# A change to a kernel

A Trainium2 kernel in raw Bass. Each change is traced through the code before it is run; then its result is given, and at the end why.

## The inputs

From the reference program:

~~~python
kernel_name = 'mk_adaln_ffn_d2_seqx_r8_21e392'
~~~

The reference program's inputs, by name, type and shape:

~~~text
x: float32 [128, 32, 512]
cond_128: float32 [128, 128]
fside_S_0: float32 [32]
L0_cond_weight: float32 [32, 8, 9]
L0_cond_c_weight: float32 [32, 128]
L0_ffn_W_base: float32 [512, 512]
L0_ffn_b_base: float32 [512]
L0_ffn_W_router: float32 [8, 512]
L0_ffn_A: float32 [8, 16, 512]
L0_ffn_B: float32 [8, 512, 16]
L1_cond_W0: float32 [128, 128]
L1_cond_b0: float32 [128]
L1_cond_W1: float32 [128, 128]
L1_cond_b1: float32 [128]
L1_cond_W2: float32 [128, 8]
L1_cond_b2: float32 [8]
L1_cond_weight: float32 [8, 32, 32, 1]
L1_cond_bias_k: float32 [8, 32]
L1_ffn_W_base: float32 [512, 512]
L1_ffn_b_base: float32 [512]
L1_ffn_W_router: float32 [8, 512]
L1_ffn_A: float32 [8, 16, 512]
L1_ffn_B: float32 [8, 512, 16]
~~~

## The kernel

This version passes the check below. Lines that stand in the diff are not repeated here, as marked.

~~~python
# ... lines 1 to 3 stand in the diff
F32 = mybir.dt.float32
F32R = mybir.dt.float32r
U32 = mybir.dt.uint32
ALU = mybir.AluOpType
ACT = mybir.ActivationFunctionType
AX = mybir.AxisListType
P = 128
N, C, D = 128, 32, 512
# ... lines 12 to 29 stand in the diff
        def sb(name, shape, dt=F32):
            return ctx.enter_context(nc.sbuf_tensor(name, shape, dt))
        def bank(name):
# ... lines 33 to 40 stand in the diff
        base_raw1 = sb("base_raw1", [P, KT, D])
        base_raws = [base_raw, base_raw1]
        base_w = [sb(f"base_w{y}", [P, 2, KT, D], F32R) for y in range(2)]
# ... lines 44 to 74 stand in the diff
        mix_part = [sb(f"mix_part{p}", [P, P], F32R) for p in range(2)]
        y1 = sb("y1", [P, D])
        yT = [[sb(f"yT{y}_{p}", [P, KT, P], F32R) for p in range(2)] for y in range(2)]
        res = sb("res", [P, D])
        ar_lo = [sb(f"ar_lo{y}", [P, AR]) for y in range(2)]
        ar = [sb(f"ar{y}", [P, AR]) for y in range(2)]
        top = [sb(f"top{y}", [P, 8]) for y in range(2)]
        top_i = [sb(f"top_i{y}", [P, 8], U32) for y in range(2)]
        top_f = [sb(f"top_f{y}", [P, 2]) for y in range(2)]
        ratio = [sb(f"ratio{y}", [P, 1]) for y in range(2)]
        denom = [sb(f"denom{y}", [P, 1]) for y in range(2)]
        wts = [sb(f"wts{y}", [P, 2]) for y in range(2)]
        gates = [sb(f"gates{y}", [P, 3, E]) for y in range(2)]
        hw = [sb(f"hw{y}", [P, ER]) for y in range(2)]
        hwT = [[sb(f"hwT{y}_{p}", [P, P], F32R) for p in range(2)] for y in range(2)]
        ps_conv, ps_t0, ps_mix, ps_t1 = bank("ps_conv"), bank("ps_t0"), bank("ps_mix"), bank("ps_t1")
        ps_out = [bank("ps_out0"), bank("ps_out1")]
        ps_ar = [bank("ps_ar0"), bank("ps_ar1")]
# ... lines 93 to 106 stand in the diff
        for n in ["ar", "arlo", "top", "ratio", "hw", "hwt", "hwh", "hwl", "yh", "yl", "b", "route"]:
            s[n] = [sem(f"s_{n}{y}") for y in range(2)]
        def need(eng, semaphore, value):
            if isinstance(value, int) and value <= 0:
                return
            eng.wait_ge(semaphore, value)
        def stages(eng, step):
            def at(t):
                step(t, lambda k: 0 <= t + k < TILES)
            for t in range(-1, 3):
                at(t)
            with eng.Fori(3, TILES - 2) as t:
# ... lines 119 to 144 stand in the diff
            sp.dma_start(bias[1][:, :], d["bias1"]).then_inc(l_bias[1], 16)
            def step(t, has):
                if has(0) and has(1):
                    load_tok(t + 1)
                if has(0) and has(2):
                    load_x(t + 2)
                if has(-2):
                    sp.wait_ge(s["out"], t - 1)
                    sp.dma_start(d["out"][t - 2], res[:, :]).then_inc(stored, 16)
            stages(sp, step)
            sp.wait_ge(stored, 16 * TILES)
        @block.tensor
        def _(pe):
            mm = nc.tensor.matmul
            def conv(t):
                if isinstance(t, int) and t == 0:
                    pe.wait_ge(conv_w_hi, 1)
# ... lines 162 to 186 stand in the diff
                       skip_group_check=True)
                pe.wait_ge(s["yl"][y], t + 1)
                for k in range(KT):
                    last = mm(ps_ar[y][:, 0:AR], yT[y][LO][:, k, :], ar_w[y][:, k, HI, :],
                              start=False, stop=(k == KT - 1), skip_group_check=True)
                last.then_inc(s["ar"][y], 1)
            def base_product(y, t, half):
                if half == 0:
                    if isinstance(t, int) and t == 0:
                        pe.wait_ge(w_hi[y], 2)
                        pe.wait_ge(w_lo[y], 2)
                    need(pe, s["x1"] if y == 0 else s["out"], t)
                for k in range(half * KT // 2, (half + 1) * KT // 2):
                    for n, (dp, wp) in enumerate(SPLITS):
                        mm(ps_out[y][:, :], yT[y][dp][:, k, :], base_w[y][:, wp, k, :],
# ... lines 202 to 208 stand in the diff
                    pe.wait_ge(w_lo[y], 3)
                pe.wait_ge(s["hwh"][y], t + 1)
                for n, (dp, wp) in enumerate(SPLITS):
                    if dp == LO:
                        pe.wait_ge(s["hwl"][y], t + 1)
                    last = mm(ps_out[y][:, :], hwT[y][dp][:, :], lb_w[y][:, wp, :],
                              start=False, stop=(n == len(SPLITS) - 1))
                last.then_inc(s["b"][y], 1)
            def mix_product(t):
                need(pe, s["y1"], t)
                for p, q in ((s["x1h"], s["mh"]), (s["x1l"], s["ml"])):
                    pe.wait_ge(p, t + 1)
                    pe.wait_ge(q, t + 1)
                for n, (dp, wp) in enumerate(SPLITS):
# ... lines 223 to 246 stand in the diff
                                  start=True, stop=True)
                    last.then_inc(mixk_mm, 1)
            def step(t, has):
                if has(0):
                    ar_product(0, t)
                if has(-2):
                    b_product(1, t - 2)
                if has(-1):
                    mix_product(t - 1)
# ... lines 256 to 262 stand in the diff
                if has(-1):
# ... lines 264 to 280 stand in the diff
            stages(pe, step)
        @block.scalar
# ... lines 283 to 304 stand in the diff
                act.wait_ge(l_base[y], 16)
# ... lines 306 to 319 stand in the diff
            def second_half(y, t):
                act.wait_ge(s["ar"][y], t + 1)
                need(act, s["hw"][y], t)
                copy(ar_lo[y][:, :], ps_ar[y][:, AR:2 * AR]).then_inc(s["arlo"][y], 1)
            def exp_ratio(y, t):
                act.wait_ge(s["top"][y], t + 1)
                nc.scalar.activation(ratio[y][:, :], top[y][:, 0:1], ACT.Exp, scale=-1.0,
                                     bias=top[y][:, 1:2]).then_inc(s["ratio"][y], 1)
            def turned_hw(y, t):
                act.wait_ge(s["hwt"][y], t + 1)
                need(act, s["b"][y], t)
                copy(hwT[y][HI][:, :], ps_ar[y][:, HWT]).then_inc(s["hwh"][y], 1)
            def step(t, has):
# ... lines 333 to 338 stand in the diff
                    nc.scalar.activation(y1[:, :], ps_mix[:, :], ACT.Identity,
                                         bias=mix_bias[:, bass.ds(t - 1, 1)]).then_inc(s["y1"], 1)
                    act.wait_ge(s["t1"], t)
                    need(act, s["b"][1], t - 1)
                    copy(yT[1][HI][:, :, :].rearrange("p a b -> p (a b)"), ps_t1[:, :]).then_inc(s["yh"][1], 1)
# ... lines 344 to 350 stand in the diff
                if has(-1):
                    second_half(1, t - 1)
                    exp_ratio(1, t - 1)
                if has(0):
                    act.wait_ge(s["x1"], t + 1)
                    need(act, s["mix"], t)
                    copy(x1_part[HI][:, :], x1[:, :]).then_inc(s["x1h"], 1)
                if has(2):
                    split_x(t + 2)
# ... lines 360 to 400 stand in the diff
                v.tensor_copy(att_mT[:, :], ps_t1[0:SPT * E, 0:N]).then_inc(mlp_dve, 1)
# ... lines 402 to 413 stand in the diff
                    dve.wait_ge(s["route"][y], t * LINKS + n)
                dve.wait_ge(s["arlo"][y], t + 1)
                link(v.tensor_tensor(ar[y][:, ER:AR], ps_ar[y][:, ER:AR], ar_lo[y][:, ER:AR], ALU.add))
# ... lines 417 to 422 stand in the diff
                link(v.max_index(top_i[y][:, :], top[y][:, :], ar[y][:, ER:AR]))
                done(3)
                link(v.reciprocal(wts[y][:, 0:1], denom[y][:, :]))
                done(4)
                link(v.tensor_copy(top_f[y][:, :], top_i[y][:, 0:2]))
# ... lines 428 to 438 stand in the diff
                v.tensor_tensor(hw[y][:, :].rearrange("p (e r) -> p e r", e=E),
                                ar[y][:, 0:ER].rearrange("p (e r) -> p e r", e=E),
                                gates[y][:, 2, :].unsqueeze(2).to_broadcast([P, E, R]),
                                ALU.mult).then_inc(s["hw"][y], 1)
# ... lines 443 to 456 stand in the diff
                        yT[1][HI][:, :, :].rearrange("p a b -> p (a b)").bitcast(F32)).then_inc(s["yl"][1], 1)
# ... lines 458 to 489 stand in the diff
                    low_weights(1)
            stages(dve, step)
        @block.gpsimd
        def _(pool):
# ... lines 494 to 500 stand in the diff
                    split_x(0)
                if has(-1):
                    if isinstance(t, int) and t == 1:
                        pool.wait_ge(l_bias[1], 16)
                    need(pool, s["out"], t - 1)
                    pool.wait_ge(s["x1"], t)
                    g.tensor_tensor(x1b[:, :], x1[:, :], bias[1][:, :], ALU.add).then_inc(s["x1b"], 1)
                if has(0):
                    if isinstance(t, int) and t == 0:
                        pool.wait_ge(l_bias[0], 16)
                    pool.wait_ge(tok_loaded, 16 * (t + 1))
                    need(pool, s["x1"], t)
                    g.tensor_tensor(xb[:, :], x_tok[:, :], bias[0][:, :], ALU.add).then_inc(s["xb"], 1)
                    pool.wait_ge(s["mh"], t + 1)
                    g.tensor_tensor(mix_part[LO][:, :],
                                    mix[:, bass.ds(t * SPT, SPT), :].rearrange("p a b -> p (a b)"),
                                    mix_part[HI][:, :].bitcast(F32), ALU.subtract).then_inc(s["ml"], 1)
                    pool.wait_ge(s["x1h"], t + 1)
                    g.tensor_tensor(x1_part[LO][:, :], x1[:, :], x1_part[HI][:, :].bitcast(F32),
                                    ALU.subtract).then_inc(s["x1l"], 1)
                if has(2):
                    split_x(t + 2)
            stages(pool, step)
def kernel(**inputs):
    import numpy as np
    import concourse.bacc as bacc
# ... lines 527 to 545 stand in the diff
    for j in range(SPT):
        kern[j, :, :, j, :] = wk
        bk[j, :, j, :] = i["L1_cond_bias_k"]
    def weights(layer, order):
        wb, a, r, b = (i[f"L{layer}_ffn_{n}"] for n in ("W_base", "A", "W_router", "B"))
        ar = np.concatenate([a.reshape(ER, D).T, r.T], axis=1)
        return {
            f"base{layer}": order(wb.T), f"ar{layer}": order(ar),
            f"lb{layer}": b.transpose(0, 2, 1).reshape(ER, D),
# ... lines 555 to 576 stand in the diff
    d = {k: nc.dram_tensor(f"in_{k}", a.shape, F32, kind="ExternalInput").ap() for k, a in arrays.items()}
    d["out"] = nc.dram_tensor("out", (TILES, P, D), F32, kind="ExternalOutput").ap()
    build(nc, d)
    r = run(nc, [{f"in_{k}": a for k, a in arrays.items()}], core_ids=[0])
    return r.results[0]["out"].reshape(N, C, D)
~~~

## The check

Each version is built for the chip and then run in the instruction-level simulator with its race detector on. The run must end, and the outputs must be finite and agree with the reference within bounds. A version can fail by a data race, a semaphore race, a deadlock, NaN or inf, wrong values, a read of memory that it has not written, or a refusal by the build. The simulator fills memory that was never written with NaN and refuses most reads of bytes that still belong to an earlier tile.

## Change 1, to the kernel above

~~~diff
--- before.py
+++ after.py
@@ -1,3 +1,4 @@
+import numpy as np
 import concourse.bass as bass
 from concourse import mybir
 from contextlib import ExitStack
@@ -12,18 +13,25 @@
 SPT = P // C
 TILES = N // SPT
 TAPS, GROUPS = 9, 4
-PH = 4
+PH = 8
 NB = D // PH
-NBP = NB + 2
-SHIFTS = 3
+NBP = NB + 1
+SHIFTS = 2
+HALVES = 2
+CH = C // HALVES
+HP = P // 2
 KT = D // P
 E, R = 8, 16
 ER = E * R
 AR = ER + E
 SCALING = 2.0
 HI, LO = 0, 1
+PAIRS = [0, 2, 1, 3]
+YH = [4, 1]
 SPLITS = [(HI, HI), (HI, LO), (LO, HI)]
 LINKS = 9
+PACK = {"condT": N, "cw": HALVES * P, "W0": P, "W1": P, "W2": E, "side": HALVES, "b0": 1, "b1": 1,
+        "b2": E, "ident": P, "iota": E, "own": SPT * E}
 def build(nc, d):
     ctx = ExitStack()
     with ctx:
@@ -33,8 +41,8 @@
             return ctx.enter_context(nc.psum_tensor(name, [P, 512], F32))
         def sem(name):
             return ctx.enter_context(nc.semaphore(name))
-        conv_raw = sb("conv_raw", [P, SHIFTS, P])
-        conv_w = sb("conv_w", [P, 2, SHIFTS, P], F32R)
+        conv_raw = sb("conv_raw", [P, HALVES, SHIFTS, P])
+        conv_w = sb("conv_w", [P, 2, HALVES, SHIFTS, P], F32R)
         base_raw = sb("base_raw", [P, KT, D])
         ar_raw = [sb(f"ar_raw{y}", [P, KT, AR]) for y in range(2)]
         lb_raw = [sb(f"lb_raw{y}", [P, D]) for y in range(2)]
@@ -44,31 +52,25 @@
         ar_w = [sb(f"ar_w{y}", [P, KT, 2, AR], F32R) for y in range(2)]
         lb_w = [sb(f"lb_w{y}", [P, 2, D], F32R) for y in range(2)]
         bias = [sb(f"bias{y}", [P, D]) for y in range(2)]
-        ident = sb("ident", [P, P])
-        iota = sb("iota", [P, E])
-        condT = sb("condT", [P, N])
-        cw_sb = sb("cw_sb", [P, P])
-        side_sb = sb("side_sb", [P, 1])
-        conv_bias = sb("conv_bias", [P, N])
-        w01 = sb("w01", [P, 2, P])
-        w2_sb = sb("w2_sb", [P, E])
-        b01 = sb("b01", [P, 2])
-        b2_sb = sb("b2_sb", [P, E])
+        pack = sb("pack", [P, sum(PACK.values())])
+        at = dict(zip(PACK, np.cumsum([0, *PACK.values()])))
+        condT, cw_sb, w0_sb, w1_sb, w2_sb, side_sb, b0_sb, b1_sb, b2_sb, ident, iota, own = (
+            pack[:, int(at[k]):int(at[k]) + n] for k, n in PACK.items())
+        conv_bias = sb("conv_bias", [P, HALVES, N])
         hid = sb("hid", [P, 2, N])
         att = sb("att", [P, 4, E])
         att_s = sb("att_s", [P, 4])
-        own = sb("own", [P, SPT, E])
         att_m = sb("att_m", [P, SPT, E])
         att_mT = sb("att_mT", [SPT * E, N])
         kern_sb = sb("kern_sb", [SPT * E, C, P])
         bk_sb = sb("bk_sb", [SPT * E, P])
         mix = sb("mix", [P, N, C])
         mix_bias = sb("mix_bias", [P, TILES])
-        x_raw = sb("x_raw", [P, SPT, NBP])
-        x_part = [sb(f"x_part{p}", [P, SPT, NBP], F32R) for p in range(2)]
+        x_raw = sb("x_raw", [P, HALVES, SPT, NBP])
+        x_part = [sb(f"x_part{p}", [P, HALVES, SPT, NBP], F32R) for p in range(2)]
         x_tok = sb("x_tok", [P, D])
         xb = sb("xb", [P, D])
-        y0 = sb("y0", [P, SPT, NB])
+        y0 = sb("y0", [P, HALVES, SPT, NB])
         x1 = sb("x1", [P, D])
         x1b = sb("x1b", [P, D])
         x1_part = [sb(f"x1_part{p}", [P, D], F32R) for p in range(2)]
@@ -93,14 +95,15 @@
         HWT = slice(2 * AR, 2 * AR + P)
         l_conv, l_base, l_ar, l_lb, l_bias = sem("l_conv"), [sem("l_base0"), sem("l_base1")], \
             [sem("l_ar0"), sem("l_ar1")], [sem("l_lb0"), sem("l_lb1")], [sem("l_bias0"), sem("l_bias1")]
-        l_const, l_cond, l_mlp, l_kern = sem("l_const"), sem("l_cond"), sem("l_mlp"), sem("l_kern")
+        l_pack, l_kern = sem("l_pack"), sem("l_kern")
         x_loaded, tok_loaded, stored = sem("x_loaded"), sem("tok_loaded"), sem("stored")
         conv_w_hi, conv_w_lo = sem("conv_w_hi"), sem("conv_w_lo")
         w_hi = [sem("w_hi0"), sem("w_hi1")]
         w_lo = [sem("w_lo0"), sem("w_lo1")]
         cb_mm, cb_ready = sem("cb_mm"), sem("cb_ready")
         mlp_mm, mlp_act, mlp_dve = sem("mlp_mm"), sem("mlp_act"), sem("mlp_dve")
-        mixk_mm, mixk_ready, mixb_ready = sem("mixk_mm"), sem("mixk_ready"), sem("mixb_ready")
+        mixk_mm, mixb_ready = sem("mixk_mm"), sem("mixb_ready")
+        mixk_ready = [sem("mixk_ready0"), sem("mixk_ready1")]
         names = ["xh", "xl", "xb", "conv", "y0", "t0", "x1", "x1h", "x1l", "x1b", "mh", "ml",
                  "mix", "y1", "t1", "out"]
         s = {n: sem("s_" + n) for n in names}
@@ -119,26 +122,34 @@
                 step(t, lambda k: True)
             for t in range(TILES - 2, TILES + 2):
                 at(t)
+        def quarter(part, hi, sample):
+            rows, tokens = slice(hi * HP, (hi + 1) * HP), slice(sample * HP, (sample + 1) * HP)
+            return (yT[0][part][rows, :, tokens].rearrange("p k (m o) -> p k m o", o=CH),
+                    ps_t0[tokens, :].rearrange("p (m l o) -> p l m o", m=SPT, l=PH)[:, hi * KT:(hi + 1) * KT])
+        def mixing_group(q):
+            return (mix[:, :, 4 * q:4 * q + 4],
+                    (ps_mix, ps_out[1])[q % 2][:, :].rearrange("p (c n) -> p n c", c=4))
         block = ctx.enter_context(nc.Block())
         @block.sync
         def _(sp):
             def load_x(t):
                 need(sp, s["xh"], t)
                 need(sp, s["xl"], t)
-                sp.dma_start(x_raw[:, :, :], d["x_phase"][t]).then_inc(x_loaded, 16)
+                sp.dma_start(x_raw[:, :, :, :], d["x_phase"][t]).then_inc(x_loaded, 16)
             def load_tok(t):
                 need(sp, s["xb"], t)
                 sp.dma_start(x_tok[:, :], d["x_tok"][t]).then_inc(tok_loaded, 16)
-            sp.dma_start(conv_raw[:, :, :], d["conv_w"]).then_inc(l_conv, 16)
+            sp.dma_start(pack[:, :], d["pack"]).then_inc(l_pack, 16)
+            sp.dma_start(conv_raw[:, :, :, :], d["conv_w"]).then_inc(l_conv, 16)
             load_x(0)
+            sp.dma_start(kern_sb[:, :, :], d["kern"]).then_inc(l_kern, 16)
+            sp.dma_start(bk_sb[:, :], d["bk"]).then_inc(l_kern, 16)
             sp.dma_start(ar_raw[0][:, :, :], d["ar0"]).then_inc(l_ar[0], 16)
             sp.dma_start(base_raws[0][:, :, :], d["base0"]).then_inc(l_base[0], 16)
             sp.dma_start(lb_raw[0][:, :], d["lb0"]).then_inc(l_lb[0], 16)
             sp.dma_start(bias[0][:, :], d["bias0"]).then_inc(l_bias[0], 16)
             load_tok(0)
             load_x(1)
-            sp.dma_start(kern_sb[:, :, :], d["kern"]).then_inc(l_kern, 16)
-            sp.dma_start(bk_sb[:, :], d["bk"]).then_inc(l_kern, 16)
             sp.dma_start(ar_raw[1][:, :, :], d["ar1"]).then_inc(l_ar[1], 16)
             sp.dma_start(base_raws[1][:, :, :], d["base1"]).then_inc(l_base[1], 16)
             sp.dma_start(lb_raw[1][:, :], d["lb1"]).then_inc(l_lb[1], 16)
@@ -162,25 +173,35 @@
                     pe.wait_ge(conv_w_lo, 1)
                 need(pe, s["y0"], t)
                 pe.wait_ge(s["xh"], t + 1)
-                pairs = [(shift, dp, wp) for dp, wp in SPLITS for shift in range(SHIFTS)]
-                for n, (shift, dp, wp) in enumerate(pairs):
-                    if n == 2 * SHIFTS:
-                        pe.wait_ge(s["xl"], t + 1)
-                    last = mm(ps_conv[:, :], conv_w[:, wp, shift, :], x_part[dp][:, :, shift:shift + NB],
-                              start=(n == 0), stop=(n == len(pairs) - 1))
+                for h in range(HALVES):
+                    for n, (dp, wp) in enumerate(SPLITS):
+                        if h == 0 and dp == LO:
+                            pe.wait_ge(s["xl"], t + 1)
+                        for shift in range(SHIFTS):
+                            last = mm(ps_conv[:, h * SPT * NB:(h + 1) * SPT * NB], conv_w[:, wp, h, shift, :],
+                                      x_part[dp][:, h, :, shift:shift + NB], start=(n == 0 and shift == 0),
+                                      stop=(n == len(SPLITS) - 1 and shift == SHIFTS - 1))
                 last.then_inc(s["conv"], 1)
-            def turn(y, src, dst, ready, free, done, t):
-                need(pe, free, t)
-                pe.wait_ge(ready, t + 1)
+            def turn0(t):
+                need(pe, s["yl"][0], t)
+                pe.wait_ge(s["y0"], t + 1)
+                for pair in range(SPT // 2):
+                    for h in range(HALVES):
+                        k = pair * HALVES + h
+                        last = nc.tensor.transpose(ps_t0[:, k * P:(k + 1) * P], y0[:, h, 2 * pair:2 * pair + 2, :], ident)
+                last.then_inc(s["t0"], 1)
+            def turn1(t):
+                need(pe, s["yl"][1], t)
+                pe.wait_ge(s["y1"], t + 1)
                 for k in range(KT):
-                    last = nc.tensor.transpose(dst[:, k * P:(k + 1) * P], src[:, k * P:(k + 1) * P], ident[:, :])
-                last.then_inc(done, 1)
+                    last = nc.tensor.transpose(ps_t1[:, k * P:(k + 1) * P], y1[:, k * P:(k + 1) * P], ident)
+                last.then_inc(s["t1"], 1)
             def ar_product(y, t):
                 if isinstance(t, int) and t == 0:
                     pe.wait_ge(w_hi[y], 1)
                     pe.wait_ge(w_lo[y], 1)
                 need(pe, s["hwl"][y], t)
-                pe.wait_ge(s["yh"][y], t + 1)
+                pe.wait_ge(s["yh"][y], (t + 1) * YH[y])
                 for k in range(KT):
                     mm(ps_ar[y][:, 0:2 * AR], yT[y][HI][:, k, :],
                        ar_w[y][:, k, :, :].rearrange("p a b -> p (a b)"), start=(k == 0), stop=False,
@@ -202,7 +223,7 @@
                            start=(k == 0 and n == 0), stop=False)
             def turn_hw(y, t):
                 pe.wait_ge(s["hw"][y], t + 1)
-                nc.tensor.transpose(ps_ar[y][:, HWT], hw[y][:, :], ident[:, :]).then_inc(s["hwt"][y], 1)
+                nc.tensor.transpose(ps_ar[y][:, HWT], hw[y][:, :], ident).then_inc(s["hwt"][y], 1)
             def b_product(y, t):
                 if isinstance(t, int) and t == 0:
                     pe.wait_ge(w_hi[y], 3)
@@ -223,24 +244,25 @@
                     last = mm(ps_mix[:, :], mix_part[wp][:, :], x1_part[dp][:, :],
                               start=(n == 0), stop=(n == len(SPLITS) - 1))
                 last.then_inc(s["mix"], 1)
-            pe.wait_ge(l_cond, 48)
-            mm(ps_mix[:, 0:N], cw_sb[:, :], condT[:, :], start=True, stop=True).then_inc(cb_mm, 1)
-            pe.wait_ge(l_mlp, 96)
-            mm(ps_t1[:, 0:N], w01[:, 0, :], condT[:, :], start=True, stop=True).then_inc(mlp_mm, 1)
+            pe.wait_ge(l_pack, 16)
+            for h in range(HALVES):
+                last = mm(ps_mix[:, h * N:(h + 1) * N], cw_sb[:, h * P:(h + 1) * P], condT, start=True, stop=True)
+            last.then_inc(cb_mm, 1)
+            mm(ps_t1[:, 0:N], w0_sb, condT, start=True, stop=True).then_inc(mlp_mm, 1)
             pe.wait_ge(mlp_act, 1)
-            mm(ps_t1[:, N:2 * N], w01[:, 1, :], hid[:, 0, :], start=True, stop=True).then_inc(mlp_mm, 1)
+            mm(ps_t1[:, N:2 * N], w1_sb, hid[:, 0, :], start=True, stop=True).then_inc(mlp_mm, 1)
             pe.wait_ge(mlp_act, 2)
-            mm(ps_t1[:, 2 * N:2 * N + E], hid[:, 1, :], w2_sb[:, :], start=True, stop=True).then_inc(mlp_mm, 1)
+            mm(ps_t1[:, 2 * N:2 * N + E], hid[:, 1, :], w2_sb, start=True, stop=True).then_inc(mlp_mm, 1)
             def mixing_setup():
                 pe.wait_ge(mlp_dve, 4)
                 nc.tensor.transpose(ps_t1[0:SPT * E, 0:N], att_m[:, :, :].rearrange("p a b -> p (a b)"),
-                                    ident[:, :]).then_inc(mlp_mm, 1)
+                                    ident).then_inc(mlp_mm, 1)
                 pe.wait_ge(mlp_dve, 5)
                 pe.wait_ge(l_kern, 32)
                 mm(ps_t1[:, N:2 * N], bk_sb[:, :], att_mT[:, :], start=True, stop=True).then_inc(mlp_mm, 1)
                 for q in range(C // 4):
                     if q >= 2:
-                        pe.wait_ge(mixk_ready, q - 1)
+                        pe.wait_ge(mixk_ready[q % 2], q // 2)
                     ps = (ps_mix, ps_out[1])[q % 2]
                     for c in range(4):
                         last = mm(ps[:, c * N:(c + 1) * N], kern_sb[:, 4 * q + c, :], att_mT[:, :],
@@ -256,7 +278,7 @@
                 if has(0):
                     base_product(0, t, 0)
                 if has(-1):
-                    turn(1, y1, ps_t1, s["y1"], s["yl"][1], s["t1"], t - 1)
+                    turn1(t - 1)
                 if has(0):
                     base_product(0, t, 1)
                     turn_hw(0, t)
@@ -264,17 +286,14 @@
                     ar_product(1, t - 1)
                 if has(0):
                     b_product(0, t)
-                if isinstance(t, int) and t == 0:
-                    mixing_setup()
                 if has(1):
                     conv(t + 1)
                 if has(-1):
                     base_product(1, t - 1, 0)
                 if has(1):
-                    if isinstance(t, int) and t == -1:
-                        pe.wait_ge(l_const, 48)
-                    turn(0, y0[:, :, :].rearrange("p a b -> p (a b)"), ps_t0, s["y0"], s["yl"][0],
-                         s["t0"], t + 1)
+                    turn0(t + 1)
+                if isinstance(t, int) and t == -1:
+                    mixing_setup()
                 if has(-1):
                     base_product(1, t - 1, 1)
                     turn_hw(1, t - 1)
@@ -283,22 +302,10 @@
         def _(act):
             def copy(dst, src):
                 return nc.scalar.activation(dst, src, ACT.Copy)
-            act.dma_start(condT[:, :], d["condT"]).then_inc(l_cond, 16)
-            act.dma_start(cw_sb[:, :], d["cw"]).then_inc(l_cond, 16)
-            act.dma_start(side_sb[:, :], d["side"]).then_inc(l_cond, 16)
-            act.dma_start(w01[:, 0, :], d["W0"]).then_inc(l_mlp, 16)
-            act.dma_start(w01[:, 1, :], d["W1"]).then_inc(l_mlp, 16)
-            act.dma_start(w2_sb[:, :], d["W2"]).then_inc(l_mlp, 16)
-            act.dma_start(b01[:, 0:1], d["b0"]).then_inc(l_mlp, 16)
-            act.dma_start(b01[:, 1:2], d["b1"]).then_inc(l_mlp, 16)
-            act.dma_start(b2_sb[:, :], d["b2"]).then_inc(l_mlp, 16)
-            act.dma_start(ident[:, :], d["ident"]).then_inc(l_const, 16)
-            act.dma_start(iota[:, :], d["iota"]).then_inc(l_const, 16)
-            act.dma_start(own[:, :, :], d["own"]).then_inc(l_const, 16)
             def split_x(t):
                 act.wait_ge(x_loaded, 16 * (t + 1))
                 need(act, s["conv"], t)
-                copy(x_part[HI][:, :, :], x_raw[:, :, :]).then_inc(s["xh"], 1)
+                copy(x_part[HI][:, :, :, :], x_raw[:, :, :, :]).then_inc(s["xh"], 1)
             def split_weights(y):
                 act.wait_ge(l_ar[y], 16)
                 copy(ar_w[y][:, :, HI, :], ar_raw[y][:, :, :]).then_inc(w_hi[y], 1)
@@ -306,14 +313,14 @@
                 copy(base_w[y][:, HI, :, :], base_raws[y][:, :, :]).then_inc(w_hi[y], 1)
                 act.wait_ge(l_lb[y], 16)
                 copy(lb_w[y][:, HI, :], lb_raw[y][:, :]).then_inc(w_hi[y], 1)
+            act.wait_ge(l_pack, 16)
+            act.wait_ge(mlp_mm, 1)
+            nc.scalar.activation(hid[:, 0, :], ps_t1[:, 0:N], ACT.Gelu, bias=b0_sb).then_inc(mlp_act, 1)
             act.wait_ge(l_conv, 16)
-            copy(conv_w[:, HI, :, :], conv_raw[:, :, :]).then_inc(conv_w_hi, 1)
+            copy(conv_w[:, HI, :, :, :], conv_raw[:, :, :, :]).then_inc(conv_w_hi, 1)
+            act.wait_ge(mlp_mm, 2)
+            nc.scalar.activation(hid[:, 1, :], ps_t1[:, N:2 * N], ACT.Gelu, bias=b1_sb).then_inc(mlp_act, 1)
             split_x(0)
-            for n in range(2):
-                act.wait_ge(mlp_mm, n + 1)
-                nc.scalar.activation(hid[:, n, :], ps_t1[:, n * N:(n + 1) * N], ACT.Gelu,
-                                     bias=b01[:, n:n + 1]).then_inc(mlp_act, 1)
-            split_weights(0)
             act.wait_ge(mlp_dve, 2)
             nc.scalar.activation(att[:, 1, :], att[:, 0, :], ACT.Exp, bias=att_s[:, 0:1],
                                  accum_out=att_s[:, 1:2]).then_inc(mlp_act, 1)
@@ -333,6 +340,8 @@
                 if has(0):
                     second_half(0, t)
                     exp_ratio(0, t)
+                    if isinstance(t, int) and t == 0:
+                        split_weights(1)
                 if has(-1):
                     act.wait_ge(s["mix"], t)
                     need(act, s["t1"], t - 1)
@@ -344,7 +353,8 @@
                 if has(0):
                     turned_hw(0, t)
                     if isinstance(t, int) and t == 0:
-                        act.wait_ge(mixk_ready, C // 4)
+                        act.wait_ge(mixk_ready[0], C // 8)
+                        act.wait_ge(mixk_ready[1], C // 8)
                     need(act, s["mix"], t)
                     copy(mix_part[HI][:, :], mix[:, bass.ds(t * SPT, SPT), :].rearrange("p a b -> p (a b)")
                          ).then_inc(s["mh"], 1)
@@ -360,41 +370,52 @@
                 if has(1):
                     act.wait_ge(s["t0"], t + 2)
                     need(act, s["b"][0], t + 1)
-                    copy(yT[0][HI][:, :, :].rearrange("p l (j o) -> p l j o", o=C),
-                         ps_t0[:, :].rearrange("p (j l o) -> p l j o", j=SPT, l=PH)).then_inc(s["yh"][0], 1)
+                    for hi in range(2):
+                        for sample in range(2):
+                            dst, src = quarter(HI, hi, sample)
+                            copy(dst, src).then_inc(s["yh"][0], 1)
+                if isinstance(t, int) and t == -1:
+                    split_weights(0)
+                    for q in range(1, C // 4, 2):
+                        act.wait_ge(mixk_mm, q + 1)
+                        copy(*mixing_group(q)).then_inc(mixk_ready[1], 1)
                 if has(-1):
                     turned_hw(1, t - 1)
-                if isinstance(t, int) and t == 0:
-                    split_weights(1)
             stages(act, step)
         @block.vector
         def _(dve):
             v = nc.vector
             def low(dst, src, hi):
                 return v.tensor_tensor(dst, src, hi, ALU.subtract)
-            def low_weights(y):
+            def low_weights(y, between=lambda n: None):
                 dve.wait_ge(w_hi[y], 1)
                 low(ar_w[y][:, :, LO, :], ar_raw[y][:, :, :], ar_w[y][:, :, HI, :].bitcast(F32)).then_inc(w_lo[y], 1)
+                between(0)
                 dve.wait_ge(w_hi[y], 2)
                 low(base_w[y][:, LO, :, :], base_raws[y][:, :, :],
                     base_w[y][:, HI, :, :].bitcast(F32)).then_inc(w_lo[y], 1)
+                between(1)
                 dve.wait_ge(w_hi[y], 3)
                 low(lb_w[y][:, LO, :], lb_raw[y][:, :], lb_w[y][:, HI, :].bitcast(F32)).then_inc(w_lo[y], 1)
             dve.wait_ge(conv_w_hi, 1)
-            low(conv_w[:, LO, :, :], conv_raw[:, :, :], conv_w[:, HI, :, :].bitcast(F32)).then_inc(conv_w_lo, 1)
+            low(conv_w[:, LO, :, :, :], conv_raw[:, :, :, :],
+                conv_w[:, HI, :, :, :].bitcast(F32)).then_inc(conv_w_lo, 1)
             dve.wait_ge(cb_mm, 1)
-            v.tensor_scalar(conv_bias[:, :], ps_mix[:, 0:N], side_sb[:, 0:1], None, ALU.add).then_inc(cb_ready, 1)
+            dve.wait_ge(l_pack, 16)
+            for h in range(HALVES):
+                v.tensor_scalar(conv_bias[:, h, :].rearrange("p (t q a) -> p t a q", q=2, a=2),
+                                ps_mix[:, h * N:(h + 1) * N].rearrange("p (t a q) -> p t a q", q=2, a=2),
+                                side_sb[:, h:h + 1], None, ALU.add).then_inc(cb_ready, 1)
             def softmax_setup():
                 dve.wait_ge(mlp_mm, 3)
-                v.tensor_tensor(att[:, 0, :], ps_t1[:, 2 * N:2 * N + E], b2_sb[:, :], ALU.add).then_inc(mlp_dve, 1)
+                v.tensor_tensor(att[:, 0, :], ps_t1[:, 2 * N:2 * N + E], b2_sb, ALU.add).then_inc(mlp_dve, 1)
                 dve.wait_ge(mlp_dve, 1)
                 v.tensor_reduce(att_s[:, 0:1], att[:, 0, :], AX.X, ALU.max, negate=True).then_inc(mlp_dve, 1)
                 dve.wait_ge(mlp_act, 3)
                 v.reciprocal(att_s[:, 2:3], att_s[:, 1:2]).then_inc(mlp_dve, 1)
                 dve.wait_ge(mlp_dve, 3)
-                dve.wait_ge(l_const, 48)
                 v.scalar_tensor_tensor(out=att_m[:, :, :], in0=att[:, 1:2, :].to_broadcast([P, SPT, E]),
-                                       scalar=att_s[:, 2:3], in1=own[:, :, :], op0=ALU.mult,
+                                       scalar=att_s[:, 2:3], in1=own.rearrange("p (j e) -> p j e", e=E), op0=ALU.mult,
                                        op1=ALU.mult).then_inc(mlp_dve, 1)
             def mixing_setup():
                 dve.wait_ge(mlp_mm, 4)
@@ -402,12 +423,10 @@
                 dve.wait_ge(mlp_mm, 5)
                 v.tensor_reduce(mix_bias[:, :], ps_t1[:, N:2 * N].rearrange("p (t j) -> p t j", j=SPT),
                                 AX.X, ALU.add).then_inc(mixb_ready, 1)
-                for q in range(C // 4):
-                    dve.wait_ge(mixk_mm, q + 1)
-                    ps = (ps_mix, ps_out[1])[q % 2]
-                    v.tensor_copy(mix[:, :, 4 * q:4 * q + 4],
-                                  ps[:, :].rearrange("p (c n) -> p n c", c=4)).then_inc(mixk_ready, 1)
-            def route(y, t):
+            def mixing_copy(q):
+                dve.wait_ge(mixk_mm, q + 1)
+                v.tensor_copy(*mixing_group(q)).then_inc(mixk_ready[0], 1)
+            def route(y, t, meanwhile, before_last):
                 def link(instruction):
                     instruction.then_inc(s["route"][y], 1)
                 def done(n):
@@ -417,6 +436,7 @@
                 done(1)
                 link(v.tensor_tensor(ar[y][:, 0:ER], ps_ar[y][:, 0:ER], ar_lo[y][:, 0:ER], ALU.add))
                 v.max(top[y][:, :], ar[y][:, ER:AR]).then_inc(s["top"][y], 1)
+                meanwhile()
                 dve.wait_ge(s["ratio"][y], t + 1)
                 link(v.tensor_scalar(denom[y][:, :], ratio[y][:, :], 1.0 / SCALING, 1.0 / SCALING,
                                      ALU.mult, ALU.add))
@@ -428,11 +448,12 @@
                 done(5)
                 link(v.tensor_tensor(wts[y][:, 1:2], ratio[y][:, :], wts[y][:, 0:1], ALU.mult))
                 done(6)
-                v.tensor_scalar(gates[y][:, 0, :], iota[:, :], top_f[y][:, 0:1], wts[y][:, 0:1],
+                v.tensor_scalar(gates[y][:, 0, :], iota, top_f[y][:, 0:1], wts[y][:, 0:1],
                                 ALU.is_equal, ALU.mult)
                 done(7)
-                link(v.tensor_scalar(gates[y][:, 1, :], iota[:, :], top_f[y][:, 1:2], wts[y][:, 1:2],
+                link(v.tensor_scalar(gates[y][:, 1, :], iota, top_f[y][:, 1:2], wts[y][:, 1:2],
                                      ALU.is_equal, ALU.mult))
+                before_last()
                 done(8)
                 link(v.tensor_tensor(gates[y][:, 2, :], gates[y][:, 0, :], gates[y][:, 1, :], ALU.add))
                 done(9)
@@ -443,14 +464,40 @@
             def turned_hw(y, t):
                 dve.wait_ge(s["hwh"][y], t + 1)
                 low(hwT[y][LO][:, :], ps_ar[y][:, HWT], hwT[y][HI][:, :].bitcast(F32)).then_inc(s["hwl"][y], 1)
+            def result(t):
+                dve.wait_ge(s["b"][1], t + 1)
+                dve.wait_ge(s["x1b"], t + 1)
+                need(dve, stored, t * 16)
+                v.tensor_tensor(res[:, :], ps_out[1][:, :], x1b[:, :], ALU.add).then_inc(s["out"], 1)
+            def middle(t):
+                dve.wait_ge(s["b"][0], t + 1)
+                dve.wait_ge(s["xb"], t + 1)
+                need(dve, s["x1h"], t)
+                need(dve, s["x1l"], t)
+                need(dve, s["x1b"], t)
+                v.tensor_tensor(x1[:, :], ps_out[0][:, :], xb[:, :], ALU.add).then_inc(s["x1"], 1)
+            def conv_out(t):
+                if isinstance(t, int) and t == 0:
+                    dve.wait_ge(cb_ready, HALVES)
+                dve.wait_ge(s["conv"], t + 1)
+                need(dve, s["t0"], t)
+                v.tensor_tensor(y0[:, :, :, :], ps_conv[:, :].rearrange("p (h j b) -> p h j b", h=HALVES, j=SPT),
+                                conv_bias[:, :, bass.ds(t * SPT, SPT)].unsqueeze(3)
+                                .to_broadcast([P, HALVES, SPT, NB]), ALU.add).then_inc(s["y0"], 1)
             def step(t, has):
-                if has(0):
-                    route(0, t)
-                if has(-2):
-                    dve.wait_ge(s["b"][1], t - 1)
-                    dve.wait_ge(s["x1b"], t - 1)
-                    need(dve, stored, (t - 2) * 16)
-                    v.tensor_tensor(res[:, :], ps_out[1][:, :], x1b[:, :], ALU.add).then_inc(s["out"], 1)
+                def meanwhile0():
+                    if has(-2):
+                        result(t - 2)
+                def meanwhile1():
+                    if has(0):
+                        middle(t)
+                def before_last1():
+                    if has(1):
+                        conv_out(t + 1)
+                if has(0):
+                    route(0, t, meanwhile0, lambda: None)
+                else:
+                    meanwhile0()
                 if has(-1):
                     dve.wait_ge(s["yh"][1], t)
                     low(yT[1][LO][:, :, :].rearrange("p a b -> p (a b)"), ps_t1[:, :],
@@ -458,32 +505,23 @@
                 if has(0):
                     turned_hw(0, t)
                 if has(-1):
-                    route(1, t - 1)
-                if has(0):
-                    dve.wait_ge(s["b"][0], t + 1)
-                    dve.wait_ge(s["xb"], t + 1)
-                    need(dve, s["x1h"], t)
-                    need(dve, s["x1l"], t)
-                    need(dve, s["x1b"], t)
-                    v.tensor_tensor(x1[:, :], ps_out[0][:, :], xb[:, :], ALU.add).then_inc(s["x1"], 1)
-                if isinstance(t, int) and t == 0:
+                    route(1, t - 1, meanwhile1, before_last1)
+                else:
+                    meanwhile1()
+                    before_last1()
+                if isinstance(t, int) and t == -1:
+                    softmax_setup()
                     mixing_setup()
                 if has(1):
-                    if isinstance(t, int) and t == -1:
-                        dve.wait_ge(cb_ready, 1)
-                    dve.wait_ge(s["conv"], t + 2)
-                    need(dve, s["t0"], t + 1)
-                    v.tensor_tensor(y0[:, :, :], ps_conv[:, :].rearrange("p (j b) -> p j b", j=SPT),
-                                    conv_bias[:, bass.ds((t + 1) * SPT, SPT)].unsqueeze(2).to_broadcast([P, SPT, NB]),
-                                    ALU.add).then_inc(s["y0"], 1)
-                    if isinstance(t, int) and t == -1:
-                        low_weights(0)
-                        softmax_setup()
-                    dve.wait_ge(s["yh"][0], t + 2)
-                    low(yT[0][LO][:, :, :].rearrange("p l (j o) -> p l j o", o=C),
-                        ps_t0[:, :].rearrange("p (j l o) -> p l j o", j=SPT, l=PH),
-                        yT[0][HI][:, :, :].rearrange("p l (j o) -> p l j o", o=C).bitcast(F32)
-                        ).then_inc(s["yl"][0], 1)
+                    for n, (hi, sample) in enumerate([(0, 0), (0, 1), (1, 0), (1, 1)]):
+                        dve.wait_ge(s["yh"][0], (t + 1) * YH[0] + n + 1)
+                        dst, src = quarter(LO, hi, sample)
+                        last = low(dst, src, quarter(HI, hi, sample)[0].bitcast(F32))
+                    last.then_inc(s["yl"][0], 1)
+                if isinstance(t, int) and t == -1:
+                    mixing_copy(0)
+                    low_weights(0, lambda n: mixing_copy(2 * n + 2))
+                    mixing_copy(6)
                 if has(-1):
                     turned_hw(1, t - 1)
                 if isinstance(t, int) and t == 0:
@@ -494,7 +532,7 @@
             g = nc.gpsimd
             def split_x(t):
                 pool.wait_ge(s["xh"], t + 1)
-                g.tensor_tensor(x_part[LO][:, :, :], x_raw[:, :, :], x_part[HI][:, :, :].bitcast(F32),
+                g.tensor_tensor(x_part[LO][:, :, :, :], x_raw[:, :, :, :], x_part[HI][:, :, :, :].bitcast(F32),
                                 ALU.subtract).then_inc(s["xl"], 1)
             def step(t, has):
                 if isinstance(t, int) and t == -1:
@@ -527,19 +565,21 @@
     from concourse.bass_utils import run_bass_kernel_spmd as run
     i = {k: np.asarray(v) for k, v in inputs.items()}
     x = i["x"]
-    xp = np.zeros((TILES, C, PH, SPT, NBP), x.dtype)
-    xp[..., 1:NB + 1] = x.reshape(TILES, SPT, C, NB, PH).transpose(0, 2, 4, 1, 3)
+    lead = TAPS // 2
+    xp = np.zeros((TILES, SPT, HALVES, CH, NBP, PH), x.dtype)
+    xp.reshape(TILES, SPT, HALVES, CH, NBP * PH)[..., lead:lead + D] = x.reshape(TILES, SPT, HALVES, CH, D)
+    xp = xp.transpose(0, 3, 5, 2, 1, 4)[..., PAIRS, :]
     w = i["L0_cond_weight"]
-    cw = np.zeros((C, PH, SHIFTS, PH, C), w.dtype)
+    cw = np.zeros((CH, PH, HALVES, SHIFTS, PH, CH), w.dtype)
     cg = C // GROUPS
     for sh in range(SHIFTS):
         for pi in range(PH):
             for po in range(PH):
-                k = PH * (sh - 1) + pi - po + TAPS // 2
+                k = PH * sh + pi - po
                 if 0 <= k < TAPS:
-                    for q in range(GROUPS):
-                        at = slice(q * cg, (q + 1) * cg)
-                        cw[at, pi, sh, po, at] = w[at, :, k].T
+                    for g in range(GROUPS):
+                        h, q = divmod(g * cg, CH)
+                        cw[q:q + cg, pi, h, sh, po, q:q + cg] = w[g * cg:(g + 1) * cg, :, k].T
     wk = i["L1_cond_weight"][..., 0]
     kern = np.zeros((SPT, E, C, SPT, C), wk.dtype)
     bk = np.zeros((SPT, E, SPT, C), wk.dtype)
@@ -555,22 +595,27 @@
             f"bias{layer}": np.tile(i[f"L{layer}_ffn_b_base"], (P, 1)),
         }
     f = np.float32
-    arrays = {
-        "x_phase": xp.reshape(TILES, P, SPT, NBP),
-        "x_tok": x.reshape(TILES, P, D),
-        "conv_w": cw.reshape(P, SHIFTS, P),
-        **weights(0, lambda a: a.reshape(P, KT, -1)),
-        **weights(1, lambda a: a.reshape(KT, P, -1).transpose(1, 0, 2)),
+    halves = lambda a: np.concatenate([np.tile(a[..., h * CH:(h + 1) * CH], PH) for h in range(HALVES)], -1)
+    pack = {
         "condT": i["cond_128"].T,
-        "cw": np.tile(i["L0_cond_c_weight"].T, (1, PH)),
-        "side": np.tile(i["fside_S_0"], PH)[:, None],
+        "cw": halves(i["L0_cond_c_weight"].T),
         "W0": i["L1_cond_W0"], "W1": i["L1_cond_W1"], "W2": i["L1_cond_W2"],
+        "side": halves(i["fside_S_0"]).reshape(HALVES, P).T,
         "b0": i["L1_cond_b0"][:, None], "b1": i["L1_cond_b1"][:, None],
         "b2": np.tile(i["L1_cond_b2"], (P, 1)),
-        "kern": kern.reshape(SPT * E, C, P), "bk": bk.reshape(SPT * E, P),
         "ident": np.eye(P, dtype=f),
         "iota": np.tile(np.arange(E, dtype=f), (P, 1)),
-        "own": np.repeat(np.tile(np.eye(SPT, dtype=f), (P // SPT, 1)), E, axis=1).reshape(P, SPT, E),
+        "own": np.repeat(np.tile(np.eye(SPT, dtype=f), (P // SPT, 1)), E, axis=1),
+    }
+    assert {k: a.shape[1] for k, a in pack.items()} == PACK
+    arrays = {
+        "x_phase": xp.reshape(TILES, P, HALVES, SPT, NBP),
+        "x_tok": x.reshape(TILES, P, D),
+        "conv_w": cw.reshape(P, HALVES, SHIFTS, P),
+        **weights(0, lambda a: a.reshape(NB, 2, KT, -1).transpose(1, 0, 2, 3).reshape(P, KT, -1)),
+        **weights(1, lambda a: a.reshape(KT, P, -1).transpose(1, 0, 2)),
+        "pack": np.concatenate(list(pack.values()), axis=1),
+        "kern": kern.reshape(SPT * E, C, P), "bk": bk.reshape(SPT * E, P),
     }
     arrays = {k: np.ascontiguousarray(a) for k, a in arrays.items()}
     nc = bacc.Bacc("TRN2", target_bir_lowering=False, num_devices=1)
~~~

### Trace

1. Hunks, in order.
   - Constants: PH 8, NB 64, NBP 65, SHIFTS 2, HALVES 2, CH 16, HP 64; PAIRS, YH, PACK are new.
   - Buffers: `conv_raw`, `conv_w`, `x_raw`, `x_part`, `y0`, `conv_bias` gain a halves axis; the small constants become slices of `pack`.
   - Semaphores: `l_pack` replaces three; `mixk_ready` becomes two.
   - Helpers `quarter` (`yT[0]`, `ps_t0`) and `mixing_group`.
   - SP: pack load first, kern and bk earlier.
   - PE: conv by half into `ps_conv`; `turn0`, `turn1`; `ar_product` waits `(t + 1) * YH[y]`; `mixing_setup` moves to t = -1.
   - ACT: DMAs removed, Gelus earlier, four quarter copies, odd mixing copies, weight splits moved.
   - DVE: `conv_bias` permuted, even mixing copies, `result`, `middle`, `conv_out` placed inside `route`; quarter subtractions.
   - Host: x, conv weights, layer-0 weight order, pack.

2. Host convolution layout. Does k match? The padded index is p + k with lead 4, and p = 8b + po, so (b + sh)·8 + pi gives k = 8·sh + pi − po, the printed formula. The largest po + k is 15, so two shifts and 65 blocks (520 ≥ 516) suffice. Rows are ci·8 + pi in both `xp` and `cw`; columns are po·16 + co. Group g = 3 gives `divmod(24, 16)` = (1, 8): half 1, rows 8 to 15. Consistent.

3. Sample permutation. PAIRS puts samples 0, 2, 1, 3 at positions 0 to 3. `conv_bias` writes position q·2 + a from sample a·2 + q: 0, 2, 1, 3. They agree.

4. Turned layout. `turn0` slot k = pair·2 + h takes positions 2·pair and 2·pair + 1, so PSUM row = a·64 + b and column = k·128 + po·16 + co. In `quarter`, m = pair·2 + h, l = po, and `hi` selects po 4·hi to 4·hi + 3. The destination is partition hi·64 + b, slot po mod 4, token a·64 + pair·32 + h·16 + co. The sample is 2a + pair, so the token is 32·sample + channel. Host weights `reshape(NB, 2, KT, -1).transpose(1, 0, 2, 3)` put d = 8b + 4hi + k at partition hi·64 + b, slot k. This matches for base0 and ar0.

5. Pack. Widths are 128+256+128+128+8+2+1+1+8+128+8+32 = 828, and host dictionary order equals PACK order. PE, ACT and DVE each run `wait_ge(l_pack, 16)` before their first slice; Pool reads none. The removed l_cond, l_mlp and l_const waits are therefore replaced. kern and bk retain `wait_ge(l_kern, 32)`.

6. Conv accumulation. Both halves share bank `ps_conv`. The Trainium skill's PSUM page says a start clears the bits, not the data, over the bank. Half 0 ends its six matmuls before half 1 starts, so its sums survive. The xl wait at h = 0 covers h = 1 on the same queue.

7. Setup deadlock? PE issues the condition products, then `conv(0)`, which needs conv_w_hi, conv_w_lo, xh and xl. ACT does Gelu 0, conv_w, Gelu 1 and `split_x(0)` before it stops at `mlp_dve` 2. DVE does conv_w LO, `conv_bias`, `conv_out(0)`, then `softmax_setup`, reaching `mlp_dve` 2. ACT does Exp; DVE reaches 4. PE has done `turn0(0)` and enters `mixing_setup`; DVE reaches 5 and reduces `mix_bias`. No cycle.

8. Mixing loop. q = 2, 4, 6 wait `mixk_ready[0]` at 1, 2, 3; q = 3, 5, 7 wait `[1]` at 1, 2, 3. ACT begins odd copies after `split_weights(0)`, which depends only on DMA. DVE copies 0 and 2, then 4 (mixk_mm 5, needing ACT's q = 1 copy), then 6. The hooks run between w_hi waits that ACT meets in `split_weights(0)`, before its odd copies. Both counters end at 4, and ACT waits C // 8 = 4 on each before reading `mix`. `mixb_ready` has no waiter, but DVE reduces `mix_bias` before its mixing copies, so ready0 ≥ 4 covers it.

9. Main loop order. At step t, DVE `result(t-2)` waits b[1] = t − 1; PE issues `b_product(1, t-2)` after `ar_product(0, t)`, and needs nothing later in `route(0)`. `middle(t)` waits b[0] = t + 1, which follows DVE `turned_hw(0, t)`, already issued. `conv_out(t+1)` waits conv = t + 2; PE reaches it after `b_product(0, t)`. PE's `turn0(t+1)` then waits y0, before `turn_hw(1, t-1)` waits hw. DVE issues `conv_out` before hw. ACT issues `exp_ratio(1, t-1)` before waiting x1. At t = 32 and 33, the else branches still call `meanwhile0`. It flows.

10. Overwrites by moved work. `middle` waits x1h, x1l and x1b for the earlier tile; `result` waits stored; `conv_out` waits t0 = t. `yT[0]` HI is overwritten after b[0] = t + 1, and LO after yh. yh[0] counts 4 per tile: DVE's waits for tile 0 are 1 to 4, for tile 1 are 5 to 8, and for tile 31 are 125 to 128; PE waits 4(t + 1). ACT alone increments it. yl fires once, on the fourth subtraction of DVE's queue, which the skill describes as strict FIFO.

11. Bank `ps_t0`: can ACT and DVE meet? ACT and DVE take quarters in the same order. DVE on quarter 0 reads rows 0 to 63 while ACT on quarter 1 reads rows 64 to 127, in different quadrants. Nothing makes ACT wait for DVE before quarter 2, which reads rows 0 to 63 again. So two reads can meet in one bank and quadrant. The PSUM page says read against read also raises a collision on the chip. It concerns reads only; no byte is changed, so ordinary data-race tracking orders nothing here. Whether the simulator reports it is not shown. This stays open as a risk. PE writes are ordered by yl.

12. Operand legality. The subtraction reads PSUM from sample·64 and SBUF from hi·64: one SBUF input, so the skill's quadrant rule for two SBUF inputs does not apply, and there is only one PSUM tensor. Starts are 0 or 64. `turn0` passes a [P, 2, 64] operand that is contiguous over 128 elements; a builder rule against three dimensions is not shown. The views have at most three free dimensions, as before.

13. Forecast: layouts, counts and order all close. The riskiest new access is the quarter reading of `ps_t0` by two engines. Its data dependence is closed by `dve.wait_ge(s["yh"][0], (t + 1) * YH[0] + n + 1)`, and the read-with-read overlap is the main doubt. The version is expected to pass.

Verdict before the run: it passes the check (chance of passing: 70 in 100).

### Result

The version failed with a data race.

~~~text
PsumBankConflict: PSUM bank conflict (core 0): DVE READ(ps_t0) and the earlier Activation READ(ps_t0) both use PSUM bank 1, partitions 0-31, and nothing orders them: the earlier instruction is Activation instruction #9 and engine DVE is only synchronized with Activation instructions through #7.
Prior Instruction I-806 : ACT Activation out=[dt.float32r@yT0_0_set+32768:[[512, 64], [128, 4], [1, 64]]] in=[dt.float32@ps_t0_set+64:[[512, 64], [16, 4], [128, 4], [1, 16]], 0, 1, 0] func=ActivationFunctionType.Copy  update:S[s_yh0]++1
Current Instruction I-1079 : DVE TensorTensor wait:S[s_yh0]>=1 out=[dt.float32r@yT0_1_set:[[512, 64], [128, 4], [1, 64]]] in=[dt.float32@ps_t0_set:[[512, 64], [16, 4], [128, 4], [1, 16]], dt.float32@yT0_0_set:[[512, 64], [128, 4], [1, 64]]] op=AluOpType.subtract 
~~~

## Trying a fix

Step 11 found it: Activation #9 is `quarter(HI, 1, 0)`, rows 0-63 of `ps_t0`; DVE's `s_yh0>=1` covers only #7, quarter 0, on those rows. Quarters 3 and 1 clash likewise. DVE must wait per row half; ordering both engines by sample keeps the overlap.

~~~diff
--- before.py
+++ after.py
@@ -371,6 +371,6 @@
                     act.wait_ge(s["t0"], t + 2)
                     need(act, s["b"][0], t + 1)
-                    for hi in range(2):
-                        for sample in range(2):
+                    for sample in range(2):
+                        for hi in range(2):
                             dst, src = quarter(HI, hi, sample)
                             copy(dst, src).then_inc(s["yh"][0], 1)
@@ -514,6 +514,6 @@
                     mixing_setup()
                 if has(1):
-                    for n, (hi, sample) in enumerate([(0, 0), (0, 1), (1, 0), (1, 1)]):
-                        dve.wait_ge(s["yh"][0], (t + 1) * YH[0] + n + 1)
+                    for hi, sample in [(0, 0), (1, 0), (0, 1), (1, 1)]:
+                        dve.wait_ge(s["yh"][0], (t + 1) * YH[0] + 2 * sample + 2)
                         dst, src = quarter(LO, hi, sample)
                         last = low(dst, src, quarter(HI, hi, sample)[0].bitcast(F32))
~~~

DVE starts rows 0-63 after both Activation reads there, and rows 64-127 after all four, so concurrent reads lie in different quadrants. The count stays four per tile, and Activation waits for nothing new, so no cycle arises. `yl` still follows every quarter before PE rewrites `ps_t0`. The remaining doubt is a fault hidden later, chiefly the interleaved writes of `mix` by two engines. Chance of passing: 85 in 100.

The patched version passed the check.

The run passed, as it should if the two row halves are now kept apart; the patched version was not run on a chip. The patch cures the fault: no Activation copy of that tile that can still be running reads the rows that DVE subtracts from. It gives up the start of DVE's first subtraction beside the second copy, and keeps the overlap between the two row halves. The two hunks were tested only together.

## Why change 1 failed

The deciding rule is in the message and on the Trainium skill's PSUM page: two engines on one bank and 32-partition quadrant must be ordered, reads included. In the kernel before the change, ACT made one copy of `ps_t0` and DVE waited `s["yh"][0]` at `t + 2`, so no ACT read of that tile remained.

A chip would be harmed when the two reads overlap: the page measures the error and wrong data for ScalarE-read against VectorE-read. On a chip: not run.

The trace in hindsight. Step 11 had the pair and kept it only as a risk, on the ground that "no byte is changed". The PSUM page it cites says colliding readers mostly get wrong data, so that ground does not make the overlap harmless. The step also left open whether the simulator reports it; the run shows that the check counts such a conflict between two reads as a data race. The page's rule to guard PSUM by bank and quadrant, with `ps_t0[tokens, :]` and the wait of `n + 1`, showed the fault before the run.

Step 13 then named a line that closes only the data dependence; it orders no later ACT copy, so its claim that "layouts, counts and order all close" was false for order.

Step 10 took completion of the first three subtractions from queue FIFO, which the page states for the queue only. The check reported nothing there, and the patched version keeps the single `last.then_inc`.

To carry over. When one PSUM copy is split into pieces that a second engine follows piece by piece, list at each wait the bank and quadrants of every piece that the first engine may still be running or has yet to run, with nothing to order it against the second engine's access, and count two reads as a conflict.
